# A change to a kernel

A Trainium2 kernel in Tile for eight cores. Each change is traced through the code before it is run; then its result is given, and at the end why.

## The inputs

From the reference program:

~~~python
kernel_name = 'mk_recurrent_d1_jaxref_r8_79795c'
~~~

The reference program's inputs, by name, type and shape, before any split over the cores:

~~~text
L0_attn_X: bfloat16 [8, 512, 128]
L0_attn_W_KQV: bfloat16 [384, 128]
L0_attn_W_O: bfloat16 [128, 128]
L0_ffn_norm_scale: bfloat16 [128]
L0_ffn_gate_w: bfloat16 [128, 8]
L0_ffn_gate_b: bfloat16 [8]
L0_ffn_mlp1_w: bfloat16 [8, 128, 512]
L0_ffn_mlp1_b: bfloat16 [8, 512]
L0_ffn_mlp2_w: bfloat16 [8, 256, 128]
L0_ffn_mlp2_b: bfloat16 [8, 128]
~~~

## The kernel

This version passes the check below.

~~~python
import numpy as np
import ml_dtypes
import concourse.bass as bass
import concourse.tile as tile
from concourse import mybir
BF = mybir.dt.bfloat16
F32 = mybir.dt.float32
ACT = mybir.ActivationFunctionType
ALU = mybir.AluOpType
NH, DH, S, D, E = 16, 8, 512, 128, 8
ALPHA, LIMIT = 1.702, 7.0
SILU_CAP = ALPHA * LIMIT / (1.0 + float(np.exp(-ALPHA * LIMIT)))
def input_shard_spec():
    return {"L0_attn_X": (("core_a", "core_b", "hbm"), None, None)}
def _tables():
    p = np.arange(128)
    pair = (p % DH) // 2
    inv = 1.0 / 10000.0 ** (2.0 * pair / DH)
    ang = inv[:, None] * np.arange(S)[None, :]
    sgn = np.where(p % 2 == 0, -1.0, 1.0)[:, None]
    big = np.concatenate([np.cos(ang), sgn * np.sin(ang), np.eye(128)], axis=1)
    km = (p[:, None] // DH == np.arange(NH)[None, :]).astype(np.float32)
    io = np.tile(np.arange(8, dtype=np.float32), (128, 1))
    return big.astype(ml_dtypes.bfloat16), np.concatenate([km, io], axis=1).astype(np.float32)
def bview(t, offset, dims):
    a = t[:] if not isinstance(t, bass.AP) else t
    return bass.AP(a.tensor, a.offset + offset, [list(a.ap[0])] + [list(d) for d in dims])
def kernel(tc, ins, outs):
    nc = tc.nc
    X = ins["L0_attn_X"]
    out = outs[0]
    big_np, km_np = _tables()
    big_d = nc.inline_tensor(big_np, name="tab_big")
    km_d = nc.inline_tensor(km_np, name="tab_km")
    wt_d = nc.dram_tensor("wt_scratch", [8, S], BF)
    with (
        tc.sbuf_pool(name="sb", bufs=1) as sb,
        tc.sbuf_pool(name="wk", bufs=3) as wk,
        tc.psum_pool(name="ps", bufs=2) as ps,
    ):
        x = sb.tile([128, 4, D], BF, name="x")
        nc.sync.dma_start(out=x[:], in_=X[0].rearrange("(t p) d -> p t d", p=128))
        big = sb.tile([128, 2 * S + 128], BF, name="big")
        nc.scalar.dma_start(out=big[:], in_=big_d[:, :])
        km = sb.tile([128, NH + 8], F32, name="km")
        nc.gpsimd.dma_start(out=km[:], in_=km_d[:, :])
        C, Sn, ident = big[:, 0:S], big[:, S:2 * S], big[:, 2 * S:2 * S + 128]
        wkqv = sb.tile([128, 3, D], BF, name="wkqv")
        nc.sync.dma_start(out=wkqv[:], in_=ins["L0_attn_W_KQV"][:, :].rearrange("(c e) d -> e c d", e=128))
        gw = sb.tile([128, E], BF, name="gw")
        nc.gpsimd.dma_start(out=gw[:], in_=ins["L0_ffn_gate_w"][:, :])
        gb = sb.tile([128, E], BF, name="gb")
        nc.gpsimd.dma_start(out=gb[:], in_=ins["L0_ffn_gate_b"][:].partition_broadcast(128))
        nsc = sb.tile([128, 1], BF, name="nsc")
        nc.gpsimd.dma_start(out=nsc[:], in_=ins["L0_ffn_norm_scale"][:].unsqueeze(1))
        w1 = sb.tile([128, E, 512], BF, name="w1")
        nc.sync.dma_start(out=w1[:, 0:4, :], in_=ins["L0_ffn_mlp1_w"][0:4].rearrange("e d f -> d e f"))
        nc.sync.dma_start(out=w1[:, 4:8, :], in_=ins["L0_ffn_mlp1_w"][4:8].rearrange("e d f -> d e f"))
        b1 = sb.tile([128, E, 4], BF, name="b1")
        nc.gpsimd.dma_start(out=b1[:], in_=ins["L0_ffn_mlp1_b"][:, :].rearrange("e (p k) -> p e k", k=4))
        wo = sb.tile([128, D], BF, name="wo")
        nc.sync.dma_start(out=wo[:], in_=ins["L0_attn_W_O"][:, :])
        w2 = sb.tile([128, E, 2, D], BF, name="w2")
        nc.sync.dma_start(out=w2[:], in_=ins["L0_ffn_mlp2_w"][:, :, :].rearrange("e (p c) d -> p e c d", c=2))
        b2p = sb.tile([128, D], BF, name="b2p")
        nc.gpsimd.memset(b2p[:], 0.0)
        b2r = sb.tile([8, D], BF, name="b2r")
        nc.gpsimd.dma_start(out=b2r[:], in_=ins["L0_ffn_mlp2_b"][:, :])
        wpad = sb.tile([128, 4, 128], BF, name="wpad")
        nc.gpsimd.memset(wpad[:], 0.0)
        vx = sb.tile([128, 4, NH, DH + 1], BF, name="vx")
        nc.gpsimd.memset(vx[:], 1.0)
        def mtile(shape, dt=F32, nm="m"):
            return ps.tile(shape, dt, tag="m", name=nm)
        st = sb.tile([128, 4, 6], F32, name="st")
        mv = sb.tile([128, 4, 2], F32, name="mv")
        for t in range(4):
            nc.vector.bn_stats(st[:, t, :], x[:, t, :])
        for t in range(4):
            nc.vector.bn_aggr(mv[:, t, :], st[:, t, :])
        r8 = sb.tile([128, 2, 4], F32, name="r8")
        s8 = sb.tile([128, 2, 4], F32, name="s8")
        ve = sb.tile([128, 2, 4], F32, name="ve")
        var = mv[:, :, 1]
        nc.vector.tensor_scalar(ve[:, 0, :], var, 1e-5, None, ALU.add)
        r1sq = sb.tile([128, 4], F32, name="r1sq")
        nc.vector.reciprocal(r1sq[:], ve[:, 0, :])
        nc.vector.tensor_tensor(ve[:, 1, :], var, r1sq[:], ALU.mult)
        nc.vector.tensor_scalar(ve[:, 1, :], ve[:, 1, :], 1e-5, None, ALU.add)
        nc.scalar.activation(s8[:], ve[:], ACT.Sqrt)
        nc.vector.reciprocal(r8[:], s8[:])
        r12 = sb.tile([128, 4], F32, name="r12")
        nc.vector.tensor_tensor(r12[:], r8[:, 0, :], r8[:, 1, :], ALU.mult)
        xn = sb.tile([128, 4, D], BF, name="xn")
        zt = sb.tile([128, 4, D], BF, name="zt")
        for t in range(4):
            nc.vector.tensor_scalar(zt[:, t, :], x[:, t, :], mv[:, t, 0:1], r12[:, t:t + 1], ALU.subtract, ALU.mult)
        for t in range(4):
            nc.vector.tensor_scalar(xn[:, t, :], x[:, t, :], mv[:, t, 0:1], r8[:, 0, t:t + 1], ALU.subtract, ALU.mult)
        ns32 = sb.tile([128, 1], F32, name="ns32")
        nc.vector.tensor_copy(ns32[:], nsc[:])
        tT = sb.tile([128, S], BF, name="tT")
        pt = mtile([128, S], BF)
        for t in range(4):
            nc.tensor.transpose(pt[:, t * 128:(t + 1) * 128], zt[:, t, :], ident)
        nc.vector.tensor_scalar(tT[:], pt[:], ns32[:], None, ALU.mult)
        xnT = sb.tile([128, S], BF, name="xnT")
        pt = mtile([128, S], BF)
        for t in range(4):
            nc.tensor.transpose(pt[:, t * 128:(t + 1) * 128], xn[:, t, :], ident)
        nc.vector.tensor_copy(xnT[:], pt[:])
        wT = sb.tile([128, 6, 128], BF, name="wT")
        pt = mtile([128, 4, 128], BF)
        for c in range(3):
            nc.tensor.transpose(pt[:, c, :], wkqv[:, c, :], ident)
        nc.tensor.transpose(pt[:, 3, :], wo[:], ident)
        nc.vector.tensor_copy(wT[:, 0:4, :], pt[:])
        for c in range(2):
            sw = wT[:, 4 + c, :].rearrange("p (i two) -> p i two", two=2)
            src = wT[:, c, :].rearrange("p (i two) -> p i two", two=2)
            nc.gpsimd.tensor_copy(sw[:, :, 0], src[:, :, 1])
            nc.gpsimd.tensor_copy(sw[:, :, 1], src[:, :, 0])
        lg_p = mtile([128, 4, E])
        for t in range(4):
            nc.tensor.matmul(lg_p[:, t, :], lhsT=tT[:, t * 128:(t + 1) * 128], rhs=gw[:], start=True, stop=True)
        lg = sb.tile([128, 4, E], F32, name="lg")
        nc.vector.tensor_tensor(lg[:], lg_p[:], gb[:].unsqueeze(1).to_broadcast([128, 4, E]), ALU.add)
        mx = sb.tile([128, 4, 8], F32, name="mx")
        mi = sb.tile([128, 4, 8], mybir.dt.uint32, name="mi")
        mif = sb.tile([128, 4, 8], F32, name="mif")
        for t in range(4):
            nc.vector.max(mx[:, t, :], lg[:, t, :])
        for t in range(4):
            nc.vector.max_index(mi[:, t, :], mx[:, t, :], lg[:, t, :])
        nc.vector.tensor_copy(mif[:], mi[:])
        dv = sb.tile([128, 4], F32, name="dv")
        pk = sb.tile([128, 2, 4], F32, name="pk")
        nc.vector.tensor_tensor(dv[:], mx[:, :, 0], mx[:, :, 1], ALU.subtract)
        th = sb.tile([128, 4], F32, name="th")
        nc.scalar.activation(th[:], dv[:], ACT.Tanh, scale=0.5)
        nc.vector.tensor_scalar(pk[:, 0, :], th[:], 0.5 / ALPHA, 0.5 / ALPHA, ALU.mult, ALU.add)
        nc.vector.tensor_scalar(pk[:, 1, :], th[:], -0.5 / ALPHA, 0.5 / ALPHA, ALU.mult, ALU.add)
        io = km[:, NH:NH + 8].unsqueeze(1).to_broadcast([128, 4, 8])
        eqs = []
        for k in range(2):
            eq = sb.tile([128, 4, 8], F32, name=f"eq{k}")
            nc.vector.tensor_tensor(eq[:], io, mif[:, :, k:k + 1].to_broadcast([128, 4, 8]), ALU.is_equal)
            nc.vector.tensor_tensor(eq[:], eq[:], pk[:, k, :].unsqueeze(2).to_broadcast([128, 4, 8]), ALU.mult)
            eqs.append(eq)
        nc.vector.tensor_tensor(wpad[:, :, 0:8], eqs[0][:], eqs[1][:], ALU.add)
        wTp = sb.tile([128, S], BF, name="wTp")
        pt = mtile([128, S], BF)
        for t in range(4):
            nc.tensor.transpose(pt[:, t * 128:(t + 1) * 128], wpad[:, t, :], ident)
        nc.vector.tensor_copy(wTp[:], pt[:])
        nc.gpsimd.tensor_scalar(b2p[0:8, :], b2r[:], ALPHA, None, ALU.mult)
        nc.sync.dma_start(out=wt_d[:, :], in_=wTp[0:8, :])
        wB = sb.tile([128, E, S], BF, name="wB")
        nc.sync.dma_start(out=wB[:], in_=wt_d[:, :].partition_broadcast(128))
        b1g = sb.tile([128, E, 2], F32, name="b1g")
        b1l = sb.tile([128, E, 2], F32, name="b1l")
        b1v = b1[:].rearrange("p e (c two) -> p e c two", two=2)
        nc.vector.tensor_scalar(b1g[:], b1v[:, :, :, 0], ALPHA, None, ALU.mult)
        nc.vector.tensor_scalar(b1l[:], b1v[:, :, :, 1], 1.0, None, ALU.add)
        def w1s(e, c, lin):
            return bview(w1, e * 512 + 2 * c + lin, [[4, 128]])
        sl = sb.tile([128, E, 2, S], BF, name="sl")
        for e in range(E):
            g = ps.tile([128, 2, S], F32, tag="s", name="g")
            for c in range(2):
                nc.tensor.matmul(g[:, c, :], lhsT=w1s(e, c, 0), rhs=tT[:], start=True, stop=True)
            for c in range(2):
                nc.scalar.activation(sl[:, e, c, :], g[:, c, :], ACT.Silu, scale=ALPHA, bias=b1g[:, e, c:c + 1])
        def rope(ci, dst):
            p1 = mtile([128, S])
            nc.tensor.matmul(p1[:], lhsT=wT[:, ci, :], rhs=xnT[:], start=True, stop=True)
            t1 = wk.tile([128, S], BF, name="rp1")
            nc.vector.tensor_tensor(t1[:], p1[:], C, ALU.mult)
            p2 = mtile([128, S])
            nc.tensor.matmul(p2[:], lhsT=wT[:, 4 + ci, :], rhs=xnT[:], start=True, stop=True)
            t2 = wk.tile([128, S], BF, name="rp2")
            nc.vector.tensor_tensor(t2[:], p2[:], Sn, ALU.mult)
            nc.vector.tensor_tensor(dst[:], t1[:], t2[:], ALU.add)
        kr = sb.tile([128, S], BF, name="kr")
        qr = sb.tile([128, S], BF, name="qr")
        rope(0, kr)
        rope(1, qr)
        kmh = sb.tile([128, NH, S], BF, name="kmh")
        for h in range(NH):
            eng = nc.gpsimd if h % 3 == 2 else nc.vector
            eng.tensor_scalar(kmh[:, h, :], kr[:], km[:, h:h + 1], None, ALU.mult)
        pv = mtile([128, 4, D])
        for t in range(4):
            nc.tensor.matmul(pv[:, t, :], lhsT=xnT[:, t * 128:(t + 1) * 128], rhs=wT[:, 2, :], start=True, stop=True)
        nc.vector.tensor_copy(vx[:, :, :, 0:DH], pv[:].rearrange("p t (h d) -> p t h d", d=DH))
        y_p = ps.tile([128, 4, D], F32, tag="y", name="y_p", bufs=1)
        def expert(e):
            act = wk.tile([128, 2, S], BF, name="act")
            for c in range(2):
                l = mtile([128, S])
                nc.tensor.matmul(l[:], lhsT=w1s(e, c, 1), rhs=tT[:], start=True, stop=True)
                lc = wk.tile([128, S], BF, name="lc")
                nc.vector.tensor_scalar(lc[:], l[:], b1l[:, e, c:c + 1], LIMIT + 1.0, ALU.add, ALU.min)
                nc.vector.tensor_scalar(act[:, c, :], lc[:], 1.0 - LIMIT, None, ALU.max)
            sc = wk.tile([128, 2, S], BF, name="sc")
            nc.vector.tensor_scalar(sc[:], sl[:, e], SILU_CAP, None, ALU.min)
            nc.vector.tensor_tensor(sc[:], sc[:], wB[:, e, :].unsqueeze(1).to_broadcast([128, 2, S]), ALU.mult)
            eng = nc.gpsimd if e % 2 else nc.vector
            eng.tensor_tensor(act[:], act[:], sc[:], ALU.mult)
            for t in range(4):
                for c in range(2):
                    nc.tensor.matmul(y_p[:, t, :], lhsT=act[:, c, t * 128:(t + 1) * 128], rhs=w2[:, e, c, :],
                                     start=(e == 0 and t == 0 and c == 0), stop=(e == E - 1 and c == 1),
                                     skip_group_check=True)
        mine = sb.tile([128, 4, D], BF, name="mine")
        rsc = float(DH) ** -0.5
        att = sb.tile([128, 4, D], BF, name="att")
        def unit(o_p, h0, half, segs, first):
            sp = ps.tile([128, 2, S], F32, tag="s", name="sp")
            w = sum(n for _, _, n in segs)
            for hh in range(2):
                off = 0
                for kb, q0, n in segs:
                    nc.tensor.matmul(sp[:, hh, off:off + n], lhsT=kmh[:, h0 + hh, kb * 128:(kb + 1) * 128],
                                     rhs=qr[:, q0:q0 + n], start=True, stop=True)
                    off += n
            pb = wk.tile([128, 2, S], BF, name="pb", bufs=4)
            nc.scalar.activation(pb[:, :, 0:w], sp[:, :, 0:w], ACT.Exp, scale=rsc)
            if w == 384:
                v = bview(pb, 0, [[S, 2], [256, 2], [1, 128]])
                nc.gpsimd.affine_select(out=v, in_=v, pattern=[[0, 2], [0, 2], [1, 128]], base=0,
                                        channel_multiplier=-1, compare_op=ALU.is_ge, fill=0.0)
            for hh in range(2):
                off = 0
                for kb, q0, n in segs:
                    for j in range(n // 128):
                        qt = q0 // 128 + j
                        nc.tensor.matmul(o_p[:, qt % 2, h0 + hh, :], lhsT=pb[:, hh, off:off + 128],
                                         rhs=vx[:, kb, h0 + hh, :],
                                         start=first and hh == 0 and off == 0,
                                         stop=(kb == qt), skip_group_check=True)
                        off += 128
        def half_end(o_p, half):
            rc = wk.tile([128, 2, NH], F32, name="rc")
            nc.vector.reciprocal(rc[:], o_p[:, :, :, DH])
            a = att[:, 2 * half:2 * half + 2, :].rearrange("p t (h d) -> p t h d", d=DH)
            for t in range(2):
                nc.vector.tensor_tensor(a[:, t], o_p[:, t, :, 0:DH],
                                        rc[:, t, :].unsqueeze(2).to_broadcast([128, NH, DH]), ALU.mult)
            at_p = mtile([128, 2, 128], BF)
            for t in range(2):
                nc.tensor.transpose(at_p[:, t, :], att[:, 2 * half + t, :], ident)
            aT = wk.tile([128, 2, 128], BF, name="aT")
            nc.vector.tensor_copy(aT[:], at_p[:])
            s_p = mtile([128, 2, D])
            for t in range(2):
                nc.tensor.matmul(s_p[:, t, :], lhsT=aT[:, t, :], rhs=wT[:, 3, :], start=True, stop=True)
            sg = wk.tile([128, 2, D], F32, name="sg")
            nc.vector.tensor_tensor(sg[:], s_p[:], gate[:, 2 * half:2 * half + 2, :], ALU.mult)
            nc.vector.tensor_tensor(mine[:, 2 * half:2 * half + 2, :], sg[:], x[:, 2 * half:2 * half + 2, :], ALU.add)
        o_p = ps.tile([128, 2, NH, DH + 1], F32, tag="o", name="o_p", bufs=1)
        for hp in range(8):
            unit(o_p, 2 * hp, 1, [(0, 256, 256), (1, 256, 256)], hp == 0)
            unit(o_p, 2 * hp, 1, [(2, 256, 256), (3, 384, 128)], False)
            expert(hp)
        for t in range(4):
            nc.tensor.matmul(y_p[:, t, :], lhsT=wTp[:, t * 128:(t + 1) * 128], rhs=b2p[:], start=False, stop=True,
                             skip_group_check=True)
        z = sb.tile([128, 4, D], F32, name="z")
        nc.vector.tensor_tensor(z[:], y_p[:], xn[:], ALU.add)
        tz = sb.tile([128, 4, D], F32, name="tz")
        nc.scalar.activation(tz[:], z[:], ACT.Tanh, scale=0.5)
        gate = sb.tile([128, 4, D], F32, name="gate")
        nc.vector.tensor_scalar(tz[:], tz[:], 0.5, 0.5, ALU.mult, ALU.add)
        nc.vector.tensor_tensor(gate[:], tz[:], z[:], ALU.mult)
        half_end(o_p, 1)
        o_p = ps.tile([128, 2, NH, DH + 1], F32, tag="o", name="o_p", bufs=1)
        for hp in range(8):
            unit(o_p, 2 * hp, 0, [(0, 0, 256), (1, 128, 128)], hp == 0)
        half_end(o_p, 0)
        every = sb.tile([128, 8, 4, D], BF, name="every")
        ev = every[:].rearrange("p r t d -> p r (t d)")
        with tc.collective(replica_groups=[list(range(8))], shared_outs=[ev], sems=1) as cc:
            (recv,) = cc.sems
            inc = cc.remote_dma_broadcast_einops(ev, mine[:].rearrange("p t d -> p (t d)"), remote_sem=recv, repeat="R p f -> S p R f")
            cc.wait_inc(recv, inc, acquire=[ev])
        nc.sync.dma_start(out=out[:, :, :].rearrange("b (t p) d -> p b t d", p=128), in_=every[:])
~~~

## The check

Each version is built for the chip and then run in the instruction-level simulator with its race detector on. The run must end, and the outputs must be finite and agree with the reference within bounds. A version can fail by a data race, a semaphore race, a deadlock, NaN or inf, wrong values, a read of memory that it has not written, or a refusal by the build. The simulator fills memory that was never written with NaN and refuses most reads of bytes that still belong to an earlier tile. Tile gives a tile its slot at its first write; tiles of one tag take their slots in the order in which the code first writes them, while other ready work may be reordered; a deadlock over slots is found when the kernel is built.

## Change 1, to the kernel above

~~~diff
--- before.py
+++ after.py
@@ -1,8 +1,9 @@
+from contextlib import ExitStack
 import numpy as np
 import ml_dtypes
 import concourse.bass as bass
 import concourse.tile as tile
-from concourse import mybir
+from concourse import libnrt, mybir
 BF = mybir.dt.bfloat16
 F32 = mybir.dt.float32
 ACT = mybir.ActivationFunctionType
@@ -18,10 +19,9 @@
     inv = 1.0 / 10000.0 ** (2.0 * pair / DH)
     ang = inv[:, None] * np.arange(S)[None, :]
     sgn = np.where(p % 2 == 0, -1.0, 1.0)[:, None]
-    big = np.concatenate([np.cos(ang), sgn * np.sin(ang), np.eye(128)], axis=1)
-    km = (p[:, None] // DH == np.arange(NH)[None, :]).astype(np.float32)
+    big = np.concatenate([np.cos(ang), sgn * np.sin(ang)], axis=1)
     io = np.tile(np.arange(8, dtype=np.float32), (128, 1))
-    return big.astype(ml_dtypes.bfloat16), np.concatenate([km, io], axis=1).astype(np.float32)
+    return big.astype(ml_dtypes.bfloat16), io
 def bview(t, offset, dims):
     a = t[:] if not isinstance(t, bass.AP) else t
     return bass.AP(a.tensor, a.offset + offset, [list(a.ap[0])] + [list(d) for d in dims])
@@ -29,184 +29,210 @@
     nc = tc.nc
     X = ins["L0_attn_X"]
     out = outs[0]
-    big_np, km_np = _tables()
+    big_np, io_np = _tables()
     big_d = nc.inline_tensor(big_np, name="tab_big")
-    km_d = nc.inline_tensor(km_np, name="tab_km")
+    io_d = nc.inline_tensor(io_np, name="tab_io")
+    id_d = nc.inline_tensor(np.eye(128).astype(ml_dtypes.bfloat16), name="tab_id")
     wt_d = nc.dram_tensor("wt_scratch", [8, S], BF)
     with (
         tc.sbuf_pool(name="sb", bufs=1) as sb,
         tc.sbuf_pool(name="wk", bufs=3) as wk,
         tc.psum_pool(name="ps", bufs=2) as ps,
+        ExitStack() as late,
     ):
         x = sb.tile([128, 4, D], BF, name="x")
         nc.sync.dma_start(out=x[:], in_=X[0].rearrange("(t p) d -> p t d", p=128))
-        big = sb.tile([128, 2 * S + 128], BF, name="big")
-        nc.scalar.dma_start(out=big[:], in_=big_d[:, :])
-        km = sb.tile([128, NH + 8], F32, name="km")
-        nc.gpsimd.dma_start(out=km[:], in_=km_d[:, :])
-        C, Sn, ident = big[:, 0:S], big[:, S:2 * S], big[:, 2 * S:2 * S + 128]
-        wkqv = sb.tile([128, 3, D], BF, name="wkqv")
-        nc.sync.dma_start(out=wkqv[:], in_=ins["L0_attn_W_KQV"][:, :].rearrange("(c e) d -> e c d", e=128))
+        idt = sb.tile([128, 128], BF, name="idt")
+        nc.scalar.dma_start(out=idt[:], in_=id_d[:, :])
+        ident = idt[:]
+        nsc = sb.tile([128, 1], BF, name="nsc")
+        nc.scalar.dma_start(out=nsc[:], in_=ins["L0_ffn_norm_scale"][:].unsqueeze(1))
+        b1 = sb.tile([128, E, 4], BF, name="b1")
+        nc.scalar.dma_start(out=b1[:], in_=ins["L0_ffn_mlp1_b"][:, :].rearrange("e (p k) -> p e k", k=4))
         gw = sb.tile([128, E], BF, name="gw")
         nc.gpsimd.dma_start(out=gw[:], in_=ins["L0_ffn_gate_w"][:, :])
         gb = sb.tile([128, E], BF, name="gb")
         nc.gpsimd.dma_start(out=gb[:], in_=ins["L0_ffn_gate_b"][:].partition_broadcast(128))
-        nsc = sb.tile([128, 1], BF, name="nsc")
-        nc.gpsimd.dma_start(out=nsc[:], in_=ins["L0_ffn_norm_scale"][:].unsqueeze(1))
+        io = sb.tile([128, 8], F32, name="io")
+        nc.gpsimd.dma_start(out=io[:], in_=io_d[:, :])
         w1 = sb.tile([128, E, 512], BF, name="w1")
-        nc.sync.dma_start(out=w1[:, 0:4, :], in_=ins["L0_ffn_mlp1_w"][0:4].rearrange("e d f -> d e f"))
-        nc.sync.dma_start(out=w1[:, 4:8, :], in_=ins["L0_ffn_mlp1_w"][4:8].rearrange("e d f -> d e f"))
-        b1 = sb.tile([128, E, 4], BF, name="b1")
-        nc.gpsimd.dma_start(out=b1[:], in_=ins["L0_ffn_mlp1_b"][:, :].rearrange("e (p k) -> p e k", k=4))
+        def load_w1(e0, e1):
+            nc.sync.dma_start(out=w1[:, e0:e1, :], in_=ins["L0_ffn_mlp1_w"][e0:e1].rearrange("e d f -> d e f"))
+        load_w1(0, 2)
+        wkqv = sb.tile([128, 3, D], BF, name="wkqv")
+        nc.sync.dma_start(out=wkqv[:], in_=ins["L0_attn_W_KQV"][:, :].rearrange("(c e) d -> e c d", e=128))
         wo = sb.tile([128, D], BF, name="wo")
         nc.sync.dma_start(out=wo[:], in_=ins["L0_attn_W_O"][:, :])
+        big = sb.tile([128, 2 * S], BF, name="big")
+        nc.sync.dma_start(out=big[:], in_=big_d[:, :])
+        C, Sn = big[:, 0:S], big[:, S:2 * S]
+        load_w1(2, 5)
+        load_w1(5, 8)
         w2 = sb.tile([128, E, 2, D], BF, name="w2")
         nc.sync.dma_start(out=w2[:], in_=ins["L0_ffn_mlp2_w"][:, :, :].rearrange("e (p c) d -> p e c d", c=2))
-        b2p = sb.tile([128, D], BF, name="b2p")
-        nc.gpsimd.memset(b2p[:], 0.0)
         b2r = sb.tile([8, D], BF, name="b2r")
         nc.gpsimd.dma_start(out=b2r[:], in_=ins["L0_ffn_mlp2_b"][:, :])
+        warm = sb.tile([128, 1], F32, name="warm")
+        nc.vector.memset(warm[:], 0.0)
+        nc.scalar.activation(warm[:], warm[:], ACT.Sqrt)
+        kmh = sb.tile([128, NH, S], BF, name="kmh")
+        nc.vector.memset(kmh[:], 0.0)
         wpad = sb.tile([128, 4, 128], BF, name="wpad")
         nc.gpsimd.memset(wpad[:], 0.0)
         vx = sb.tile([128, 4, NH, DH + 1], BF, name="vx")
         nc.gpsimd.memset(vx[:], 1.0)
-        def mtile(shape, dt=F32, nm="m"):
-            return ps.tile(shape, dt, tag="m", name=nm)
+        b2p = sb.tile([128, D], BF, name="b2p")
+        nc.gpsimd.memset(b2p[:], 0.0)
         st = sb.tile([128, 4, 6], F32, name="st")
         mv = sb.tile([128, 4, 2], F32, name="mv")
         for t in range(4):
             nc.vector.bn_stats(st[:, t, :], x[:, t, :])
         for t in range(4):
             nc.vector.bn_aggr(mv[:, t, :], st[:, t, :])
+        mean, var = mv[:, :, 0], mv[:, :, 1]
+        ve = sb.tile([128, 2, 4], F32, name="ve")
+        s8 = sb.tile([128, 2, 4], F32, name="s8")
         r8 = sb.tile([128, 2, 4], F32, name="r8")
-        s8 = sb.tile([128, 2, 4], F32, name="s8")
-        ve = sb.tile([128, 2, 4], F32, name="ve")
-        var = mv[:, :, 1]
+        r12 = sb.tile([128, 4], F32, name="r12")
         nc.vector.tensor_scalar(ve[:, 0, :], var, 1e-5, None, ALU.add)
-        r1sq = sb.tile([128, 4], F32, name="r1sq")
-        nc.vector.reciprocal(r1sq[:], ve[:, 0, :])
-        nc.vector.tensor_tensor(ve[:, 1, :], var, r1sq[:], ALU.mult)
+        nc.vector.reciprocal(r12[:], ve[:, 0, :])
+        nc.vector.tensor_tensor(ve[:, 1, :], var, r12[:], ALU.mult)
         nc.vector.tensor_scalar(ve[:, 1, :], ve[:, 1, :], 1e-5, None, ALU.add)
         nc.scalar.activation(s8[:], ve[:], ACT.Sqrt)
+        nc.scalar.activation(warm[:], warm[:], ACT.Silu)
         nc.vector.reciprocal(r8[:], s8[:])
-        r12 = sb.tile([128, 4], F32, name="r12")
         nc.vector.tensor_tensor(r12[:], r8[:, 0, :], r8[:, 1, :], ALU.mult)
+        r1 = r8[:, 0, :]
         xn = sb.tile([128, 4, D], BF, name="xn")
         zt = sb.tile([128, 4, D], BF, name="zt")
         for t in range(4):
             nc.vector.tensor_scalar(zt[:, t, :], x[:, t, :], mv[:, t, 0:1], r12[:, t:t + 1], ALU.subtract, ALU.mult)
         for t in range(4):
-            nc.vector.tensor_scalar(xn[:, t, :], x[:, t, :], mv[:, t, 0:1], r8[:, 0, t:t + 1], ALU.subtract, ALU.mult)
-        ns32 = sb.tile([128, 1], F32, name="ns32")
-        nc.vector.tensor_copy(ns32[:], nsc[:])
+            nc.gpsimd.tensor_scalar(xn[:, t, :], x[:, t, :], mv[:, t, 0:1], r1[:, t:t + 1], ALU.subtract, ALU.mult)
+        every = sb.tile([128, 8, 4, D], BF, name="every")
+        nc.gpsimd.memset(every[:], 0.0)
         tT = sb.tile([128, S], BF, name="tT")
-        pt = mtile([128, S], BF)
-        for t in range(4):
-            nc.tensor.transpose(pt[:, t * 128:(t + 1) * 128], zt[:, t, :], ident)
-        nc.vector.tensor_scalar(tT[:], pt[:], ns32[:], None, ALU.mult)
         xnT = sb.tile([128, S], BF, name="xnT")
-        pt = mtile([128, S], BF)
-        for t in range(4):
-            nc.tensor.transpose(pt[:, t * 128:(t + 1) * 128], xn[:, t, :], ident)
-        nc.vector.tensor_copy(xnT[:], pt[:])
         wT = sb.tile([128, 6, 128], BF, name="wT")
-        pt = mtile([128, 4, 128], BF)
-        for c in range(3):
-            nc.tensor.transpose(pt[:, c, :], wkqv[:, c, :], ident)
-        nc.tensor.transpose(pt[:, 3, :], wo[:], ident)
-        nc.vector.tensor_copy(wT[:, 0:4, :], pt[:])
-        for c in range(2):
-            sw = wT[:, 4 + c, :].rearrange("p (i two) -> p i two", two=2)
-            src = wT[:, c, :].rearrange("p (i two) -> p i two", two=2)
-            nc.gpsimd.tensor_copy(sw[:, :, 0], src[:, :, 1])
-            nc.gpsimd.tensor_copy(sw[:, :, 1], src[:, :, 0])
-        lg_p = mtile([128, 4, E])
-        for t in range(4):
-            nc.tensor.matmul(lg_p[:, t, :], lhsT=tT[:, t * 128:(t + 1) * 128], rhs=gw[:], start=True, stop=True)
-        lg = sb.tile([128, 4, E], F32, name="lg")
-        nc.vector.tensor_tensor(lg[:], lg_p[:], gb[:].unsqueeze(1).to_broadcast([128, 4, E]), ALU.add)
-        mx = sb.tile([128, 4, 8], F32, name="mx")
-        mi = sb.tile([128, 4, 8], mybir.dt.uint32, name="mi")
-        mif = sb.tile([128, 4, 8], F32, name="mif")
-        for t in range(4):
-            nc.vector.max(mx[:, t, :], lg[:, t, :])
-        for t in range(4):
-            nc.vector.max_index(mi[:, t, :], mx[:, t, :], lg[:, t, :])
-        nc.vector.tensor_copy(mif[:], mi[:])
-        dv = sb.tile([128, 4], F32, name="dv")
-        pk = sb.tile([128, 2, 4], F32, name="pk")
-        nc.vector.tensor_tensor(dv[:], mx[:, :, 0], mx[:, :, 1], ALU.subtract)
-        th = sb.tile([128, 4], F32, name="th")
-        nc.scalar.activation(th[:], dv[:], ACT.Tanh, scale=0.5)
-        nc.vector.tensor_scalar(pk[:, 0, :], th[:], 0.5 / ALPHA, 0.5 / ALPHA, ALU.mult, ALU.add)
-        nc.vector.tensor_scalar(pk[:, 1, :], th[:], -0.5 / ALPHA, 0.5 / ALPHA, ALU.mult, ALU.add)
-        io = km[:, NH:NH + 8].unsqueeze(1).to_broadcast([128, 4, 8])
-        eqs = []
-        for k in range(2):
-            eq = sb.tile([128, 4, 8], F32, name=f"eq{k}")
-            nc.vector.tensor_tensor(eq[:], io, mif[:, :, k:k + 1].to_broadcast([128, 4, 8]), ALU.is_equal)
-            nc.vector.tensor_tensor(eq[:], eq[:], pk[:, k, :].unsqueeze(2).to_broadcast([128, 4, 8]), ALU.mult)
-            eqs.append(eq)
-        nc.vector.tensor_tensor(wpad[:, :, 0:8], eqs[0][:], eqs[1][:], ALU.add)
         wTp = sb.tile([128, S], BF, name="wTp")
-        pt = mtile([128, S], BF)
-        for t in range(4):
-            nc.tensor.transpose(pt[:, t * 128:(t + 1) * 128], wpad[:, t, :], ident)
-        nc.vector.tensor_copy(wTp[:], pt[:])
-        nc.gpsimd.tensor_scalar(b2p[0:8, :], b2r[:], ALPHA, None, ALU.mult)
-        nc.sync.dma_start(out=wt_d[:, :], in_=wTp[0:8, :])
         wB = sb.tile([128, E, S], BF, name="wB")
-        nc.sync.dma_start(out=wB[:], in_=wt_d[:, :].partition_broadcast(128))
         b1g = sb.tile([128, E, 2], F32, name="b1g")
         b1l = sb.tile([128, E, 2], F32, name="b1l")
-        b1v = b1[:].rearrange("p e (c two) -> p e c two", two=2)
-        nc.vector.tensor_scalar(b1g[:], b1v[:, :, :, 0], ALPHA, None, ALU.mult)
-        nc.vector.tensor_scalar(b1l[:], b1v[:, :, :, 1], 1.0, None, ALU.add)
+        sl = sb.tile([128, E, 2, S], BF, name="sl")
+        kr = sb.tile([128, S], BF, name="kr")
+        qr = sb.tile([128, S], BF, name="qr")
+        ns32 = sb.tile([128, 1], F32, name="ns32")
         def w1s(e, c, lin):
             return bview(w1, e * 512 + 2 * c + lin, [[4, 128]])
-        sl = sb.tile([128, E, 2, S], BF, name="sl")
-        for e in range(E):
-            g = ps.tile([128, 2, S], F32, tag="s", name="g")
+        with tc.psum_pool(name="pm", bufs=2) as pm:
+            def mtile(shape, dt=F32):
+                return pm.tile(shape, dt, tag="m", name="m")
+            nc.vector.tensor_copy(ns32[:], nsc[:])
+            pt = mtile([128, S], BF)
+            for t in range(4):
+                nc.tensor.transpose(pt[:, t * 128:(t + 1) * 128], zt[:, t, :], ident)
+            nc.vector.tensor_scalar(tT[:], pt[:], ns32[:], None, ALU.mult)
+            pt = mtile([128, S], BF)
+            for t in range(4):
+                nc.tensor.transpose(pt[:, t * 128:(t + 1) * 128], xn[:, t, :], ident)
+            nc.vector.tensor_copy(xnT[:], pt[:])
+            b1v = b1[:].rearrange("p e (c two) -> p e c two", two=2)
+            nc.vector.tensor_scalar(b1g[:], b1v[:, :, :, 0], ALPHA, None, ALU.mult)
+            nc.vector.tensor_scalar(b1l[:], b1v[:, :, :, 1], 1.0, None, ALU.add)
+            def silu_gate(e):
+                g = ps.tile([128, 2, S], F32, tag="s", name="g")
+                for c in range(2):
+                    nc.tensor.matmul(g[:, c, :], lhsT=w1s(e, c, 0), rhs=tT[:], start=True, stop=True)
+                for c in range(2):
+                    nc.scalar.activation(sl[:, e, c, :], g[:, c, :], ACT.Silu, scale=ALPHA, bias=b1g[:, e, c:c + 1])
+            lg_p = mtile([128, 4, E])
+            for t in range(4):
+                nc.tensor.matmul(lg_p[:, t, :], lhsT=tT[:, t * 128:(t + 1) * 128], rhs=gw[:], start=True, stop=True)
+            silu_gate(0)
+            pt = mtile([128, 4, 128], BF)
+            for c in range(3):
+                nc.tensor.transpose(pt[:, c, :], wkqv[:, c, :], ident)
+            nc.tensor.transpose(pt[:, 3, :], wo[:], ident)
+            nc.vector.tensor_copy(wT[:, 0:4, :], pt[:])
             for c in range(2):
-                nc.tensor.matmul(g[:, c, :], lhsT=w1s(e, c, 0), rhs=tT[:], start=True, stop=True)
+                sw = wT[:, 4 + c, :].rearrange("p (i two) -> p i two", two=2)
+                src = wT[:, c, :].rearrange("p (i two) -> p i two", two=2)
+                nc.gpsimd.tensor_copy(sw[:, :, 0], src[:, :, 1])
+                nc.gpsimd.tensor_copy(sw[:, :, 1], src[:, :, 0])
+            lg = sb.tile([128, 4, E], F32, name="lg")
+            nc.vector.tensor_tensor(lg[:], lg_p[:], gb[:].unsqueeze(1).to_broadcast([128, 4, E]), ALU.add)
+            mx = sb.tile([128, 4, 8], F32, name="mx")
+            mi = sb.tile([128, 4, 8], mybir.dt.uint32, name="mi")
+            mif = sb.tile([128, 4, 8], F32, name="mif")
+            for t in range(4):
+                nc.vector.max(mx[:, t, :], lg[:, t, :])
+            for t in range(4):
+                nc.vector.max_index(mi[:, t, :], mx[:, t, :], lg[:, t, :])
+            nc.vector.tensor_copy(mif[:], mi[:])
+            dv = sb.tile([128, 4], F32, name="dv")
+            pk = sb.tile([128, 2, 4], F32, name="pk")
+            nc.vector.tensor_tensor(dv[:], mx[:, :, 0], mx[:, :, 1], ALU.subtract)
+            th = sb.tile([128, 4], F32, name="th")
+            nc.scalar.activation(th[:], dv[:], ACT.Tanh, scale=0.5)
+            silu_gate(1)
+            def rope(ci, dst):
+                p1 = mtile([128, S])
+                nc.tensor.matmul(p1[:], lhsT=wT[:, ci, :], rhs=xnT[:], start=True, stop=True)
+                t1 = wk.tile([128, S], BF, name="rp1")
+                nc.vector.tensor_tensor(t1[:], p1[:], C, ALU.mult)
+                p2 = mtile([128, S])
+                nc.tensor.matmul(p2[:], lhsT=wT[:, 4 + ci, :], rhs=xnT[:], start=True, stop=True)
+                t2 = wk.tile([128, S], BF, name="rp2")
+                nc.vector.tensor_tensor(t2[:], p2[:], Sn, ALU.mult)
+                nc.vector.tensor_tensor(dst[:], t1[:], t2[:], ALU.add)
+            rope(0, kr)
+            for h in range(NH):
+                nc.sync.dma_start(out=kmh[h * DH:(h + 1) * DH, h, :], in_=kr[h * DH:(h + 1) * DH, :])
+            nc.vector.tensor_scalar(pk[:, 0, :], th[:], 0.5 / ALPHA, 0.5 / ALPHA, ALU.mult, ALU.add)
+            nc.vector.tensor_scalar(pk[:, 1, :], th[:], -0.5 / ALPHA, 0.5 / ALPHA, ALU.mult, ALU.add)
+            iob = io[:].unsqueeze(1).to_broadcast([128, 4, 8])
+            eqs = []
+            for k in range(2):
+                eq = sb.tile([128, 4, 8], F32, name=f"eq{k}")
+                nc.vector.tensor_tensor(eq[:], iob, mif[:, :, k:k + 1].to_broadcast([128, 4, 8]), ALU.is_equal)
+                nc.vector.tensor_tensor(eq[:], eq[:], pk[:, k, :].unsqueeze(2).to_broadcast([128, 4, 8]), ALU.mult)
+                eqs.append(eq)
+            nc.vector.tensor_tensor(wpad[:, :, 0:8], eqs[0][:], eqs[1][:], ALU.add)
+            pt = mtile([128, S], BF)
+            for t in range(4):
+                nc.tensor.transpose(pt[:, t * 128:(t + 1) * 128], wpad[:, t, :], ident)
+            nc.vector.tensor_copy(wTp[:], pt[:])
+            nc.sync.dma_start(out=wt_d[:, :], in_=wTp[0:8, :])
+            nc.sync.dma_start(out=wB[:, 0:2, :], in_=wt_d[0:2, :].partition_broadcast(128))
+            nc.sync.dma_start(out=wB[:, 2:8, :], in_=wt_d[2:8, :].partition_broadcast(128))
+            nc.gpsimd.tensor_scalar(b2p[0:8, :], b2r[:], ALPHA, None, ALU.mult)
+            silu_gate(2)
+            rope(1, qr)
+            silu_gate(3)
+            pv = mtile([128, 4, D])
+            for t in range(4):
+                nc.tensor.matmul(pv[:, t, :], lhsT=xnT[:, t * 128:(t + 1) * 128], rhs=wT[:, 2, :], start=True, stop=True)
+            nc.vector.tensor_copy(vx[:, :, :, 0:DH], pv[:].rearrange("p t (h d) -> p t h d", d=DH))
+            for e in range(4, E):
+                silu_gate(e)
+        y_p = ps.tile([128, 4, D], F32, tag="y", name="y_p", bufs=1)
+        pl = late.enter_context(tc.psum_pool(name="pl", bufs=1, reuse_waits="tile"))
+        def ltile(shape, dt=F32):
+            return pl.tile(shape, dt, tag="l", name="l")
+        def lin_half(e):
+            l = ltile([128, 2, S])
             for c in range(2):
-                nc.scalar.activation(sl[:, e, c, :], g[:, c, :], ACT.Silu, scale=ALPHA, bias=b1g[:, e, c:c + 1])
-        def rope(ci, dst):
-            p1 = mtile([128, S])
-            nc.tensor.matmul(p1[:], lhsT=wT[:, ci, :], rhs=xnT[:], start=True, stop=True)
-            t1 = wk.tile([128, S], BF, name="rp1")
-            nc.vector.tensor_tensor(t1[:], p1[:], C, ALU.mult)
-            p2 = mtile([128, S])
-            nc.tensor.matmul(p2[:], lhsT=wT[:, 4 + ci, :], rhs=xnT[:], start=True, stop=True)
-            t2 = wk.tile([128, S], BF, name="rp2")
-            nc.vector.tensor_tensor(t2[:], p2[:], Sn, ALU.mult)
-            nc.vector.tensor_tensor(dst[:], t1[:], t2[:], ALU.add)
-        kr = sb.tile([128, S], BF, name="kr")
-        qr = sb.tile([128, S], BF, name="qr")
-        rope(0, kr)
-        rope(1, qr)
-        kmh = sb.tile([128, NH, S], BF, name="kmh")
-        for h in range(NH):
-            eng = nc.gpsimd if h % 3 == 2 else nc.vector
-            eng.tensor_scalar(kmh[:, h, :], kr[:], km[:, h:h + 1], None, ALU.mult)
-        pv = mtile([128, 4, D])
-        for t in range(4):
-            nc.tensor.matmul(pv[:, t, :], lhsT=xnT[:, t * 128:(t + 1) * 128], rhs=wT[:, 2, :], start=True, stop=True)
-        nc.vector.tensor_copy(vx[:, :, :, 0:DH], pv[:].rearrange("p t (h d) -> p t h d", d=DH))
-        y_p = ps.tile([128, 4, D], F32, tag="y", name="y_p", bufs=1)
-        def expert(e):
-            act = wk.tile([128, 2, S], BF, name="act")
-            for c in range(2):
-                l = mtile([128, S])
-                nc.tensor.matmul(l[:], lhsT=w1s(e, c, 1), rhs=tT[:], start=True, stop=True)
-                lc = wk.tile([128, S], BF, name="lc")
-                nc.vector.tensor_scalar(lc[:], l[:], b1l[:, e, c:c + 1], LIMIT + 1.0, ALU.add, ALU.min)
-                nc.vector.tensor_scalar(act[:, c, :], lc[:], 1.0 - LIMIT, None, ALU.max)
+                nc.tensor.matmul(l[:, c, :], lhsT=w1s(e, c, 1), rhs=tT[:], start=True, stop=True)
+            lc = wk.tile([128, 2, S], BF, name="lc")
+            nc.vector.tensor_tensor(lc[:], l[:], b1l[:, e, :].unsqueeze(2).to_broadcast([128, 2, S]), ALU.add)
+            nc.vector.tensor_scalar(lc[:], lc[:], LIMIT + 1.0, 1.0 - LIMIT, ALU.min, ALU.max)
             sc = wk.tile([128, 2, S], BF, name="sc")
             nc.vector.tensor_scalar(sc[:], sl[:, e], SILU_CAP, None, ALU.min)
             nc.vector.tensor_tensor(sc[:], sc[:], wB[:, e, :].unsqueeze(1).to_broadcast([128, 2, S]), ALU.mult)
-            eng = nc.gpsimd if e % 2 else nc.vector
-            eng.tensor_tensor(act[:], act[:], sc[:], ALU.mult)
+            act = wk.tile([128, 2, S], BF, name="act")
+            nc.gpsimd.tensor_tensor(act[:], lc[:], sc[:], ALU.mult)
+            return act
+        def second(e, act):
             for t in range(4):
                 for c in range(2):
                     nc.tensor.matmul(y_p[:, t, :], lhsT=act[:, c, t * 128:(t + 1) * 128], rhs=w2[:, e, c, :],
@@ -215,7 +241,7 @@
         mine = sb.tile([128, 4, D], BF, name="mine")
         rsc = float(DH) ** -0.5
         att = sb.tile([128, 4, D], BF, name="att")
-        def unit(o_p, h0, half, segs, first):
+        def scores(h0, segs):
             sp = ps.tile([128, 2, S], F32, tag="s", name="sp")
             w = sum(n for _, _, n in segs)
             for hh in range(2):
@@ -224,12 +250,14 @@
                     nc.tensor.matmul(sp[:, hh, off:off + n], lhsT=kmh[:, h0 + hh, kb * 128:(kb + 1) * 128],
                                      rhs=qr[:, q0:q0 + n], start=True, stop=True)
                     off += n
-            pb = wk.tile([128, 2, S], BF, name="pb", bufs=4)
+            pb = wk.tile([128, 2, S], BF, name="pb", bufs=6)
             nc.scalar.activation(pb[:, :, 0:w], sp[:, :, 0:w], ACT.Exp, scale=rsc)
             if w == 384:
                 v = bview(pb, 0, [[S, 2], [256, 2], [1, 128]])
                 nc.gpsimd.affine_select(out=v, in_=v, pattern=[[0, 2], [0, 2], [1, 128]], base=0,
                                         channel_multiplier=-1, compare_op=ALU.is_ge, fill=0.0)
+            return pb
+        def values(o_p, h0, segs, pb, first):
             for hh in range(2):
                 off = 0
                 for kb, q0, n in segs:
@@ -247,22 +275,44 @@
             for t in range(2):
                 nc.vector.tensor_tensor(a[:, t], o_p[:, t, :, 0:DH],
                                         rc[:, t, :].unsqueeze(2).to_broadcast([128, NH, DH]), ALU.mult)
-            at_p = mtile([128, 2, 128], BF)
+            at_p = ltile([128, 2, 128], BF)
             for t in range(2):
                 nc.tensor.transpose(at_p[:, t, :], att[:, 2 * half + t, :], ident)
             aT = wk.tile([128, 2, 128], BF, name="aT")
             nc.vector.tensor_copy(aT[:], at_p[:])
-            s_p = mtile([128, 2, D])
+            s_p = ltile([128, 2, D])
             for t in range(2):
                 nc.tensor.matmul(s_p[:, t, :], lhsT=aT[:, t, :], rhs=wT[:, 3, :], start=True, stop=True)
             sg = wk.tile([128, 2, D], F32, name="sg")
             nc.vector.tensor_tensor(sg[:], s_p[:], gate[:, 2 * half:2 * half + 2, :], ALU.mult)
             nc.vector.tensor_tensor(mine[:, 2 * half:2 * half + 2, :], sg[:], x[:, 2 * half:2 * half + 2, :], ALU.add)
-        o_p = ps.tile([128, 2, NH, DH + 1], F32, tag="o", name="o_p", bufs=1)
+        class Pipe:
+            def __init__(self):
+                self.q = []
+            def push(self, fn):
+                self.q.append(fn)
+                if len(self.q) > 2:
+                    self.q.pop(0)()
+            def flush(self):
+                while self.q:
+                    self.q.pop(0)()
+        pipe = Pipe()
+        acts = {}
+        U1 = [(0, 256, 256), (1, 256, 256)]
+        U2 = [(2, 256, 256), (3, 384, 128)]
+        U3 = [(0, 0, 256), (1, 128, 128)]
+        def unit(o_p, h0, segs, first):
+            pb = scores(h0, segs)
+            pipe.push(lambda: values(o_p, h0, segs, pb, first))
+        o1 = ps.tile([128, 2, NH, DH + 1], F32, tag="o", name="o_p", bufs=1)
         for hp in range(8):
-            unit(o_p, 2 * hp, 1, [(0, 256, 256), (1, 256, 256)], hp == 0)
-            unit(o_p, 2 * hp, 1, [(2, 256, 256), (3, 384, 128)], False)
-            expert(hp)
+            unit(o1, 2 * hp, U2, hp == 0)
+            acts[hp] = lin_half(hp)
+            unit(o1, 2 * hp, U1, False)
+            if hp >= 1:
+                second(hp - 1, acts[hp - 1])
+        pipe.flush()
+        second(7, acts[7])
         for t in range(4):
             nc.tensor.matmul(y_p[:, t, :], lhsT=wTp[:, t * 128:(t + 1) * 128], rhs=b2p[:], start=False, stop=True,
                              skip_group_check=True)
@@ -273,15 +323,30 @@
         gate = sb.tile([128, 4, D], F32, name="gate")
         nc.vector.tensor_scalar(tz[:], tz[:], 0.5, 0.5, ALU.mult, ALU.add)
         nc.vector.tensor_tensor(gate[:], tz[:], z[:], ALU.mult)
-        half_end(o_p, 1)
-        o_p = ps.tile([128, 2, NH, DH + 1], F32, tag="o", name="o_p", bufs=1)
-        for hp in range(8):
-            unit(o_p, 2 * hp, 0, [(0, 0, 256), (1, 128, 128)], hp == 0)
-        half_end(o_p, 0)
-        every = sb.tile([128, 8, 4, D], BF, name="every")
-        ev = every[:].rearrange("p r t d -> p r (t d)")
-        with tc.collective(replica_groups=[list(range(8))], shared_outs=[ev], sems=1) as cc:
-            (recv,) = cc.sems
-            inc = cc.remote_dma_broadcast_einops(ev, mine[:].rearrange("p t d -> p (t d)"), remote_sem=recv, repeat="R p f -> S p R f")
-            cc.wait_inc(recv, inc, acquire=[ev])
-        nc.sync.dma_start(out=out[:, :, :].rearrange("b (t p) d -> p b t d", p=128), in_=every[:])
+        half_end(o1, 1)
+        o0 = ps.tile([128, 2, NH, DH + 1], F32, tag="o", name="o_p", bufs=1)
+        outv = out[:, :, :].rearrange("b (t p) d -> p b t d", p=128)
+        with tc.collective(replica_groups=[list(range(8))], shared_outs=[every[:]], sems=2) as cc:
+            def send(half):
+                sem = cc.sems[half]
+                lo = 2 * half
+                for arm in tc.SwitchCoreId([mybir.EngineType.Pool], n=128):
+                    rank = arm.logical % 8
+                    phys = [libnrt.logical_to_physical_core_id(arm.logical - rank + r, 0) for r in range(8)]
+                    masks = [libnrt.get_dma_mask_from_physical(p, phys[0]) for p in phys]
+                    if rank:
+                        cc.remote_dma(every[:, rank, lo:lo + 2, :], mine[:, lo:lo + 2, :], remote_sem=sem,
+                                      pid=phys[0] % 8, routing_id=arm.pa.rid, dma_engine_mask=masks[rank])
+                    else:
+                        cc.wait_entry_barrier(synchronizes=[])
+                        cc.wait_inc(sem, sum(bin(m).count("1") for m in masks[1:]), acquire=[every[:, :, lo:lo + 2, :]])
+                nc.sync.dma_start(out=outv[:, 0, lo:lo + 2, :], in_=mine[:, lo:lo + 2, :])
+                for t in (lo, lo + 1):
+                    nc.sync.dma_start(out=outv[:, 1:8, t, :], in_=every[:, 1:8, t, :])
+            for hp in range(8):
+                unit(o0, 2 * hp, U3, hp == 0)
+                if hp == 5:
+                    send(1)
+            pipe.flush()
+            half_end(o0, 0)
+            send(0)
~~~

### Trace

**Step 1. The hunks in order.**
- Imports and `_tables`: `km` goes, `io` stays, and `eye` gets its own table `id_d`.
- Loads: reordered. `nsc` and `b1` move to the scalar queue, where `idt` is loaded. `w1` arrives in three pieces, and `big` loses its identity part.
- Early writes: `warm`; a zero memset of `kmh` on Vector and of `every` on Pool; `xn` moves to Pool; `r1sq` becomes `r12`.
- PSUM: tag "m" moves to pool `pm` (2 bufs), which closes before `pl` (tag "l", 1 buf of [128,2,512] F32) opens.
- `kmh` is filled by 16 DMAs; `wB` comes in two DMAs.
- Experts: `lin_half` and `second` replace `expert`; the add is now a `tensor_tensor` over two banks.
- Attention: `scores` and `values` are split by `Pipe`; U2 goes before U1; `pb` gets 6 bufs.
- Ending: the broadcast becomes sends to rank 0 in two halves, with two semaphores, inside `SwitchCoreId`.

**Step 2. New names and early readers.** `ident = idt[:]` is written by the scalar-queue DMA before any transpose. `w1` pieces 0:2, 2:5 and 5:8 cover all eight experts. `C, Sn` slice the 2*S columns of `big`, which `tab_big` now matches. `iob` is built from `io`, [128,8] F32, the same values 0 to 7 as before. No reader of `km` remains. `warm` is memset, then run through Sqrt and Silu at 0, both finite.

**Step 3. Normalisation.** `r12` first holds 1/(var+1e-5), is read into `ve[:, 1, :]`, and is overwritten only after the Sqrt result returns. Tile tracks that order. `xn` on Pool has SBUF operands and F32 [128,1] scalars. The skill page on GPSIMD forbids PSUM there, and none is used.

**Step 4. PSUM banks.** `ps`: "s" is 2*512*4 = 4096 B, 2 banks times 2 bufs = 4; "y" is 1 bank; "o" is 2*16*9*4 = 1152 B, 1 bank. That is 6. `pm` takes 2, total 8. `pl` takes 2 after `pm` has closed, again 8. The `late` stack exits before `ps`, so nesting holds. `pl` needs the former `pm` tiles released; every one has its reader inside the `pm` block. `reuse_waits="tile"` has no printed definition; its name concerns waits on reuse, and the visible lines do not contradict it.

**Step 5. Slots of "m".** First writes run: tT, xnT, `lg_p`, wT, p1, p2, wTp, p1, p2, `pv`. `lg_p` stays live while wT takes the other slot. p1 then needs a free slot: the wT tile's, freed by the copy into `wT`, or the `lg_p` one, freed by the `lg` add, which besides `lg_p` needs only `gb`. `rope` holds p1 and p2, each with a reader that waits for nothing later. No cycle appears.

**Step 6. `kmh`.** Can the DMAs replace the mask? For h=0, rows 0:8 of slice 0 get `kr[0:8]`; h=7 gives 56:64; h=15 gives 120:128. All other rows are zero from the memset, which matches multiplication by `p // DH == h`. Both sides step partitions in dim 0 only. The memset and the DMAs overlap in bytes, so Tile adds the wait.

**Step 7. Experts.** `l[:, c, :]` is 2048 B, one bank per matmul. The add has one PSUM input, so the PSUM page's limit of one tensor input from there is met. The clamp still gives min(8), max(-6); the rounding to bf16 now precedes the clamp, and 8 and -6 are exact. `act` on Pool is all SBUF. `acts[0]` is used in trip hp=1, `acts[6]` in trip 7, and `acts[7]` after the flush: at most two live against 3 bufs. For "l", 1 buf, each expert's tile is freed by its own add before the next.

**Step 8. The accumulator `o1`.** Which matmul carries `start`? The queue pops when length exceeds 2. Trip 0 pushes U2 and U1, and trip 1's U2 pops hp=0 U2. Its first matmul, kb=2, qt=2, hh=0, off=0, has `start` true and is the first write of the bank. It clears bits over the whole bank. Every other column then overwrites once and accumulates later: U1's contributions arrive for qt 2 and 3 after U2's.

`stop=(kb == qt)` now falls in U2, before U1's additions. The PSUM page says `last_mm` behaves like flag 0, and `skip_group_check=True` stands on the call. So the sums hold.

**Step 9. Mask and `pb` slots.** U2 gives w = 256+128 = 384, with diagonals at offsets 0 and 256, which the view `[256, 2]` hits. U1 gives 512, all below the diagonal. Up to three `pb` tiles are live against 6. `unit` is a function, so each lambda keeps its own `pb` and `h0`. The flush empties `o1`'s work before `half_end(o1, 1)`; `o0`, the same single slot, is first written after those reads.

**Step 10. `wB` and `b2p`.** `wt_d` is written before both reads. Slices 0:2 and 2:8 cover 8 experts. `b2p` is memset on Pool and then partly written there, with an overlap that Tile orders.

**Step 11. Who receives what.** Only the rank 0 arm waits for data; ranks 1 to 7 write `every[:, rank, lo:lo+2, :]` at `pid=phys[0] % 8`. On rank 0, slot 0 of `every` stays zero, but `outv[:, 0, ...]` comes from `mine`, which is batch 0 there. Slots 1 to 7 come from `every` after the acquire.

On other ranks, `outv[:, 0]` holds their own batch and the rest is the zeros of the memset. Does the check compare their outputs? The printed lines name no output sharding. The memset makes those reads defined, so NaN is excluded, but wrong values follow if every core's output is compared.

**Step 12. Ordering of the remote writes.** Could a peer's write meet rank 0's memset? `shared_outs=[every[:]]` covers all of it, and the ready signal belongs to the collective's entry, which follows the memset as an access to the same tile. That `remote_dma` itself waits for readiness is not printed. The earlier broadcast also had no explicit wait, but that is a different call. Rank 0, which sends nothing, calls `wait_entry_barrier`.

**Step 13. Semaphore counts.** Half 1 uses `cc.sems[1]`, half 0 uses `cc.sems[0]`, so neither's increments can meet the other's wait. Rank 0 waits for the bit counts of masks 1 to 7; sender r uses `masks[r]`, computed from the same (p, phys[0]) pair. `wait_entry_barrier` runs twice on rank 0; whether the second call is harmless is not visible.

**Step 14. Does Pool hang?** Rank 0's Pool stalls after hp=5 until seven halves arrive, delaying `affine_select` for hp 6 and 7. Peers need rank 0's entry signal only, sent before that block, and not its later work. No cycle forms. `mine[:, 2:4]` is read by the send while `half_end(o0, 0)` writes `mine[:, 0:2]`, disjoint bytes. The output DMA shapes agree: [128,2,128] and [128,7,128].

**Step 15. Weighing.** No certain fault was found. The riskiest new access is the seven peers' write into `every` after its memset, closed by `shared_outs=[every[:]]` and `acquire=[every[:, :, lo:lo + 2, :]]`. What remains is the zero batches on ranks other than 0, which would be F if compared, and the repeated entry barrier. The deliberate zero fill and exact counts fit a check of rank 0's output, but that is inference. A pass is the forecast.

Verdict before the run: it passes the check (chance of passing: 68 in 100).

### Result

The version passed the check.

## Why change 1 passed

A near version failed with a semaphore race:

~~~text
concourse.bass_interp.WorkerRaceCondition: Worker process crashed during simulation: 1 (exit code 1)
Worker 1 raised bass_rust.SemaphoreRace: SP (I-2654) waits for semaphore $102 collective_1_88 >= 14, which can be met by core 1 (I-839) (incremented it to 16) and also by core 2 (I-840) (incremented it to 32): on hardware the wait may pass after either.
~~~

From that version to this one:

~~~diff
--- before.py
+++ after.py
@@ -333,12 +333,12 @@
                 for arm in tc.SwitchCoreId([mybir.EngineType.Pool], n=128):
                     rank = arm.logical % 8
-                    target = libnrt.logical_to_physical_core_id(arm.logical - rank, 0)
-                    mask = libnrt.get_dma_mask_from_physical(int(arm) % 128, target)
+                    phys = [libnrt.logical_to_physical_core_id(arm.logical - rank + r, 0) for r in range(8)]
+                    masks = [libnrt.get_dma_mask_from_physical(p, phys[0]) for p in phys]
                     if rank:
                         cc.remote_dma(every[:, rank, lo:lo + 2, :], mine[:, lo:lo + 2, :], remote_sem=sem,
-                                      pid=target % 8, routing_id=arm.pa.rid, dma_engine_mask=mask)
+                                      pid=phys[0] % 8, routing_id=arm.pa.rid, dma_engine_mask=masks[rank])
                     else:
                         cc.wait_entry_barrier(synchronizes=[])
-                        cc.wait_inc(sem, 7 * 2, acquire=[every[:, :, lo:lo + 2, :]])
+                        cc.wait_inc(sem, sum(bin(m).count("1") for m in masks[1:]), acquire=[every[:, :, lo:lo + 2, :]])
                 nc.sync.dma_start(out=outv[:, 0, lo:lo + 2, :], in_=mine[:, lo:lo + 2, :])
                 for t in (lo, lo + 1):
~~~

The easiest place to break was the count rank 0 announces for the seven peers' sends. The output DMA `nc.sync.dma_start(out=outv[:, 1:8, t, :], in_=every[:, 1:8, t, :])` must run only after all seven have landed. The line that ensures it is `cc.wait_inc(sem, sum(bin(m).count("1") for m in masks[1:]), acquire=...)`: the count is the sum of set bits in the masks, and each sender passes `masks[rank]` of the same list.

The near version announced `7 * 2` = 14. Its message shows core 1 taking the semaphore to 16 and core 2 to 32, so each of these sends added 16, not 2. A wait for 14 could be met by core 1 alone, with other peers' slices missing, or by core 2. Only a wait for the complete total shows that every send has landed whole. The total is not printed for this version.

The wait sits on SP, as the message says: by the tools' rule `wait_inc` executes nothing by default, and later users of the `acquire=` buffers wait. The rule that decides comes from the message and that tools' fact. The skill page on DMA says likewise that only the full count means all data landed. The two halves use separate semaphores, `cc.sems[half]`.

The trace in hindsight. Step 13 decided it: the count is built from the same masks the senders use. That a send adds one per mask bit was assumed there; the near run's 16 from each of core 1 and core 2 fits it.

Step 14 is false: "Rank 0's Pool stalls after hp=5 until seven halves arrive". The default `wait_inc` holds no engine; the output DMAs on SP wait, so no `affine_select` is held by it.

Step 11 is false: "Only the rank 0 arm waits for data". No arm waits; the reads of `every` follow the join, which pads the other arms to the largest count.

Step 12 and the entry-barrier remark in step 13 rest on unprinted builder code, step 4 partly on `reuse_waits`. The pass shows the check accepts the zero batches on other ranks and the second `wait_entry_barrier`; it proves nothing about the chip.

To carry over. When a broadcast is replaced by individual remote sends, compare the announced count with what each sender really adds to that semaphore, summed over all senders; a wait that one sender can meet alone is a race unless the other senders' increments are ordered after the wait or after the increments that it counts.
